# A change to a kernel

A Trainium2 kernel in raw Bass. Each change is traced through the code before it is run; then its result is given, and at the end why.

## The inputs

The reference program's inputs, by name, type and shape:

~~~text
x: float32 [64, 64, 256]
ctx_2048: float32 [64, 64, 256]
mask_Bx1xSxS2_ff0: float32 [64, 1, 64, 64]
mask_BxS2_ik0: int32 [64, 64]
L0_xattn_Wn: float32 [64, 64]
L0_xattn_bn: float32 [64]
L0_xattn_Wm: float32 [64, 64]
L0_xattn_bm: float32 [64]
L0_xattn_Wl: float32 [64, 64]
L0_xattn_bl: float32 [64]
L0_xattn_Wo: float32 [64, 64]
L0_xattn_bo: float32 [64]
L1_xattn_Wq: float32 [256, 256]
L1_xattn_bq: float32 [256]
L1_xattn_Wk: float32 [256, 64]
L1_xattn_bk: float32 [64]
L1_xattn_Wv: float32 [256, 64]
L1_xattn_bv: float32 [64]
L1_xattn_Wo: float32 [256, 256]
L1_xattn_bo: float32 [256]
L1_xattn_gamma: float32 [256]
L1_xattn_beta: float32 [256]
L2_xattn_q_w: float32 [256, 256]
L2_xattn_q_b: float32 [256]
L2_xattn_kv_w: float32 [256, 512]
L2_xattn_kv_b: float32 [512]
L2_xattn_out_w: float32 [256, 256]
L2_xattn_out_b: float32 [256]
L2_xattn_postnorm_w: float32 [256]
L2_xattn_mlp_w1: float32 [256, 1024]
L2_xattn_mlp_b1: float32 [1024]
L2_xattn_mlp_w2: float32 [1024, 256]
L2_xattn_mlp_b2: float32 [256]
L3_xattn_ln1_w: float32 [256]
L3_xattn_ln1_b: float32 [256]
L3_xattn_ln2_w: float32 [256]
L3_xattn_ln2_b: float32 [256]
L3_xattn_maa_x: float32 [256]
L3_xattn_maa_w1: float32 [256, 160]
L3_xattn_maa_w2: float32 [5, 32, 256]
L3_xattn_maa_stack: float32 [1, 5, 256]
L3_xattn_time_decay: float32 [256]
L3_xattn_td_w1: float32 [256, 64]
L3_xattn_td_w2: float32 [64, 256]
L3_xattn_u: float32 [32, 8, 1]
L3_xattn_Wr: float32 [256, 256]
L3_xattn_Wk: float32 [256, 256]
L3_xattn_Wv: float32 [256, 256]
L3_xattn_Wg: float32 [256, 256]
L3_xattn_Wo: float32 [256, 256]
L3_xattn_gn_w: float32 [256]
L3_xattn_gn_b: float32 [256]
L3_xattn_ffn_maa_k: float32 [256]
L3_xattn_ffn_maa_r: float32 [256]
L3_xattn_Wfk: float32 [256, 256]
L3_xattn_Wfr: float32 [256, 256]
L3_xattn_Wfv: float32 [256, 256]
~~~

## The kernel

This version passes the check below. Parts that the changes do not touch are left out, as marked.

~~~python
from contextlib import ExitStack
import concourse.bass as bass
from concourse import mybir
from concourse.alu_op_type import AluOpType as ALU
F32 = mybir.dt.float32
I32 = mybir.dt.int32
ACT = mybir.ActivationFunctionType
X = mybir.AxisListType.X
B, L, E = 64, 64, 256
NB = 8
NP = NB // 2
GROUPS = B // NB
TOK = NB * L
KT = E // 128
KVH, GQ, HD1 = 8, 4, 8
HD2, KEYS = 16, 2 * L
HPT = 128 // HD2
HID = 4 * E
HS = 8
NMIX, DM, DD = 5, 32, 64
# ... lines 21 to 23 left out
def _vector_rows():
    rows, at = {}, 0
# ... lines 26 to 32 left out
def build(nc, a, out):
    with ExitStack() as ctx:
        def sb(name, shape, dt=F32):
            return ctx.enter_context(nc.sbuf_tensor(name, shape, dt))
        sems = {}
        def sig(name):
            if name not in sems:
                sems[name] = ctx.enter_context(nc.semaphore(name))
            return sems[name]
# ... lines 42 to 48 left out
        def fill(pe, ring, tile):
            b = RINGS[ring][turns.get(ring, 0) % len(RINGS[ring])]
            turns[ring] = turns.get(ring, 0) + 1
            n = fills.get(b, 0)
            if n:
                pe.wait_ge(sig(f"bank{b}_free"), n)
            fills[b] = n + 1
            place[tile] = (b, n + 1)
            return banks[b], sig(f"bank{b}_full")
        def take(eng, tile):
            b, n = place[tile]
            eng.wait_ge(sig(f"bank{b}_full"), n)
            return banks[b], sig(f"bank{b}_free")
        def linker(eng, name):
            count = [0]
            def link(ins):
                count[0] += 1
                ins.then_inc(sig(name), 1)
                eng.wait_ge(sig(name), count[0])
            return link
        ident = sb("ident", [128, 128])
        block8 = sb("block8", [128, 16, 8])
        center8 = sb("center8", [128, 128])
        pick = sb("pick", [128, HS, 128])
# ... lines 73 to 82 stand in the diff
        vec = sb("vec", [128, 128])
        def v(name, n=0):
            return vec[:, ROWS[name][0] + n:ROWS[name][0] + n + 1]
        conv = {w: sb(f"conv_{w}", [128, 128]) for w in ("Wn", "Wm", "Wl", "Wo")}
# ... lines 87 to 96 stand in the diff
        maa2 = sb("maa2", [128, NMIX, E])
        td1 = sb("td1", [128, KT, DD])
        td2 = sb("td2", [128, E])
# ... lines 100 to 107 left out
        mask1 = sb("mask1", [128, NB, L])
        mask2 = sb("mask2", [128, NB, KEYS])
        s0 = sb("s0", [128, KT, NB, HS])
        hT = sb("hT", [128, KT, NB, 2, L])
# ... lines 112 to 114 left out
        xh = c0
        xr = sb("xr", [128, NP, E])
        early = sb("early", [128, 11264])
# ... lines 118 to 124 stand in the diff
        late = sb("late", [128, 10856])
        x3 = sb("x3", [128, NP, E])
        edge = sb("edge", [128, 2, KT, NB])
# ... lines 128 to 135 left out
        def cut(t, at, *shape):
            n = 1
            for size in shape:
                n *= size
            flat = t[:, at:at + n]
            if len(shape) == 1:
                return flat
            names = "abcde"[:len(shape)]
            return flat.rearrange(f"p ({' '.join(names)}) -> p {' '.join(names)}",
                                  **{k: size for k, size in zip(names, shape)})
# ... lines 146 to 152 stand in the diff
        mlT = cut(early, 2048, NP, 2, 128)
        mo = cut(early, 3072, NP, E)
# ... lines 155 to 171 stand in the diff
        sx = cut(late, 6208, KT, TOK)
        kP = cut(late, 0, KT, NB, LP)
        vP = cut(late, 1040, KT, NB, LP)
        wP = cut(late, 2080, KT, NB, LP)
        rT = cut(late, 3120, KT, TOK)
        gg = cut(late, 4144, KT, TOK)
        xm = cut(late, 7232, 2, KT, TOK)
        xf = cut(late, 9280, 2, TOK)
# ... lines 180 to 183 left out
        ruk = cut(late, 9832, KT, TOK)
        sq = cut(late, 6192, KT, TOK)
        rgn = cut(late, 7216, KT, TOK)
# ... lines 187 to 215 left out
        def normalize_ahead(dve, link):
# ... lines 217 to 228 left out
            for n in range(2 * NP):
                dst, src = (ch, c0) if n < NP else (xh0, x0)
                nc.vector.tensor_scalar(dst[:, n % NP, :], src[:, n % NP, :], mv[:, n, 0:1], rstd[:, n:n + 1],
                                        ALU.subtract, ALU.mult).then_inc(sig("ahead_ready"), 1)
        new_block()
        with nc.Block() as block:
            @block.gpsimd
            def _(pool):
                link = linker(pool, "pool_step")
# ... lines 238 to 249 stand in the diff
                    pattern = [[-step, shape[0]]] + ([[0, shape[1]]] if len(shape) > 1 else [])
                    up = [[step, shape[0]]] + ([[0, shape[1]]] if len(shape) > 1 else [])
                    link(nc.gpsimd.memset(t, 1.0))
                    link(nc.gpsimd.affine_select(out=t, in_=t, compare_op=ALU.is_ge, fill=0.0, base=0,
                                                 pattern=pattern, channel_multiplier=1))
                    link(nc.gpsimd.affine_select(out=t, in_=t, compare_op=ALU.is_ge, fill=0.0, base=width - 1,
                                                 pattern=up, channel_multiplier=-1))
                band(block8[:, :, :], (16, 8), 8, 8)
                band(hmask[:, :], (HPT,), HD2, HD2)
                band(half[:, :, :], (2, 8), 64, 64)
# ... lines 260 to 267 left out
                for row, name in srcs:
                    r, n = ROWS[row]
                    pool.dma_start(vrows[r:r + n, :], a[name].rearrange("(n p) -> n p", p=128)).then_inc(sig("more_rows_in"), 16)
                r, n = ROWS["maa"]
                pool.dma_start(vrows[r:r + n, :], a[L3 + "maa_stack"].rearrange("o f (n p) -> (o f n) p", p=128)).then_inc(sig("more_rows_in"), 16)
                r, n = ROWS["u"]
                pool.dma_start(vrows[r:r + n, :], a[L3 + "u"].rearrange("h s o -> (h s o)").rearrange("(n p) -> n p", p=128)).then_inc(sig("more_rows_in"), 16)
            @block.sync
            def _(sp):
                sp.wait_ge(sig("zeroed"), 1)
                for w in conv:
                    for h in range(2):
                        sp.dma_start(conv[w][64 * h:64 * h + 64, 64 * h:64 * h + 64], a[f"L0_xattn_{w}"]).then_inc(sig("conv_in"), 16)
                for row, name in (("bn", "L0_xattn_bn"), ("bm", "L0_xattn_bm"), ("bl", "L0_xattn_bl"),
                                  ("bo", "L0_xattn_bo"), ("bk", "L1_xattn_bk")):
                    r = ROWS[row][0]
                    sp.dma_start(vrows[r:r + 1, :].rearrange("o (h c) -> o h c", h=2),
                                 a[name].rearrange("(o n c) -> o n c", o=1, n=1).broadcast_to([1, 2, 64])).then_inc(sig("rows_in"), 16)
                r = ROWS["bq"][0]
                for h in range(2):
# ... lines 288 to 301 stand in the diff
                    sp.dma_start(t[:, :], a[name].rearrange("(o n) -> o n", o=1).broadcast_to([128, E])).then_inc(sig("spread_in"), 16)
                sp.wait_ge(sig("spread_in"), 80)
                sp.sem_inc(sig("spread_all"), 1)
            @block.scalar
            def _(act):
                link = linker(act, "act_step")
                load_ahead(act, 0, lambda: None, lambda: None)
                nc.scalar.preload_act_table_set(LOG_EXP)
# ... lines 310 to 324 stand in the diff
                    act.dma_start(maa2[r:r + 32, f, :], a["L3_xattn_maa_w2"][f]).then_inc(sig("plain_in"), 16)
# ... lines 326 to 332 stand in the diff
                pe.wait_ge(sig("bands"), 1)
                pe.wait_ge(sig("rows_all"), 1)
                pe.wait_ge(sig("more_rows_in"), 16 * (15 + 2))
                t, full = fill(pe, "turn", "vec")
                nc.tensor.transpose(t[:, 0:128], vrows, ident[:, :]).then_inc(full, 1)
                pe.wait_ge(sig("conv_in"), 128)
                t, full = fill(pe, "turn", "conv")
# ... lines 340 to 343 left out
                for n, w in enumerate(SQUARE):
                    t, full = fill(pe, "turn", w)
                    src = cut(early, 512 * n, KT, E)
                    for i in range(KT):
                        for o in range(KT):
                            ins = nc.tensor.transpose(t[:, 256 * i + 128 * o:256 * i + 128 * o + 128],
                                                      src[:, o, 128 * i:128 * i + 128], ident[:, :])
                    ins.then_inc(full, 1)
# ... lines 352 to 363 stand in the diff
                link = linker(dve, "dve_step")
# ... lines 365 to 373 stand in the diff
                normalize_ahead(dve, link)
                t, free = take(dve, "vec")
                link(nc.vector.tensor_copy(vec[:, :], t[:, 0:128]))
                dve.sem_inc(free, 1)
                for w in ("gn_w", "gn_b"):
                    r = ROWS[w][0]
                    nc.vector.tensor_scalar(vec[:, r:r + 2], vec[:, r:r + 2], 0.5, None, ALU.mult)
# ... lines 381 to 384 left out
                t, free = take(dve, "conv")
# ... lines 386 to 388 left out
                for w in SQUARE:
                    t, free = take(dve, w)
                    nc.vector.tensor_copy(wt[w][:, :, :].rearrange("p k n -> p (k n)"), t[:, :]).then_inc(free, 1)
                dve.wait_ge(sig("plain_all"), 1)
# ... lines 393 to 400 stand in the diff
                t, free = take(dve, "row2")
                link(nc.vector.tensor_tensor(row2[:, :], t[:, 0:E], row2[:, :], ALU.add))
                dve.sem_inc(free, 1)
                for t in (row2, row_b2):
                    nc.vector.tensor_tensor(t[:, :], t[:, :], cut(late, 1536, E), ALU.add)
        def clear_all():
            nums = sorted(s.num for s in sems.values())
            with nc.Block() as between:
                @between.gpsimd
                def _(pool):
# ... lines 411 to 422 left out
        due, at = {}, 0.0
# ... lines 424 to 427 left out
        UNITS = 4 * NP
        A1 = U0 + 6
# ... lines 430 to 437 left out
        def group_block(now, before, after):
# ... lines 439 to 449 left out
            with nc.Block() as block:
                @block.sync
                def _(sp):
                    if now is not None:
                        sp.dma_start(mask2[:, :, 0:L].bitcast(I32), mask2_in[now].unsqueeze(0).broadcast_to([128, NB, L])).then_inc(sig("mask2_in"), 16)
                    if before is not None:
                        for k in range(KT):
                            sp.dma_start(s0[:, k, :, :], s0_in[before][k]).then_inc(sig("s0_in"), 16)
                        for n in range(KT * HS):
                            k, j = n // HS, n % HS
                            sp.wait_ge(sig("vP_ready"), k + 1)
                            if n < 3:
                                sp.wait_ge(sig("tanh_g"), KT)
                            else:
                                sp.wait_ge(sig("kv_done"), n - 2)
                            sp.dma_start(vj[:, n % 3, :], vP[j::HS, k, :, :].rearrange("h b t -> h (b t)").unsqueeze(1).broadcast_to(
                                [16, HS, PT])).then_inc(sig(f"vj{n % 3}_in"), 16)
                        sp.wait_ge(sig("out_ready"), NP)
                        sp.dma_start(out_v[before], thn[:, :, :]).then_inc(sig("stored"), 16)
                        sp.wait_ge(sig("stored"), 16)
                @block.tensor
                def _(pe):
                    mm, tr = nc.tensor.matmul, nc.tensor.transpose
                    def product(tile, cols, terms, ring="turn"):
                        t, full = fill(pe, ring, tile)
                        for n, (lhsT, rhs) in enumerate(terms):
                            ins = mm(t[0:lhsT_cols(lhsT), 0:cols], lhsT, rhs, start=n == 0, stop=n == len(terms) - 1)
                        ins.then_inc(full, 1)
                    def flip(tile, src, ring="turn"):
# ... lines 479 to 483 left out
                    def natural(tile, q, lhsT, rhs, ring="turn"):
# ... lines 485 to 489 left out
                    def layer3(stage):
# ... lines 491 to 532 left out
                        elif stage[0] == "scan":
                            n = stage[1] - 3
                            if 0 <= n < KT * HS:
# ... lines 536 to 542 left out
                                mm(t[:, :], pick[:, j, :], rs[:, j % 2, :], start=j == 0, stop=j == HS - 1).then_inc(
# ... lines 544 to 630 left out
                        t, full = fill(pe, "turn", (tile, h))
# ... lines 632 to 700 left out
                    def scores(u):
                        if u < UNITS:
# ... lines 703 to 705 left out
                            side_by_side([("s", u), ("s", u + 1)], 1, lambda n, half: (
                                q1[HALVES[half], p, g:g + 2, :], kbd[HALVES[half], p, :, :]))
                            return
                        b = (u - UNITS) // 2
                        pe.wait_ge(sig("k2_ready"), 2 * (b // 4) + 2)
                        pe.wait_ge(sig("qring_ready"), b + 1)
                        side_by_side([("s", u), ("s", u + 1)], 4, lambda n, half: (
                            qring[HALVES[half], b % 2, n // 2, 2 * (n % 2):2 * (n % 2) + 2, :], k2T[HALVES[half], n // 2, b, :]))
                    def turned(u):
                        pe.wait_ge(sig("exp"), u + 1)
                        t, full = fill(pe, "turn", ("t", u))
                        for n in range(4):
                            ins = tr(t[:, 128 * n:128 * n + 128], soft[:, u % SOFT, 128 * n:128 * n + 128], ident[:, :])
                        ins.then_inc(full, 1)
                    def pair(c):
                        p = c % NP
# ... lines 722 to 744 stand in the diff
                        if unit(i) >= 0 and unit(i) % 2 == 0:
                            scores(unit(i))
                        if unit(i - 3) >= 0:
# ... lines 748 to 754 left out
                    for n in range(HID // 128):
                        product(("u", n), 512, [(w1[:, k, 128 * n:128 * n + 128], xnT[:, :, k, :]) for k in range(KT)])
                        step()
                    for q in range(2):
                        t, full = fill(pe, "turn", ("y2", q))
# ... lines 760 to 769 left out
                def _(act):
                    link = linker(act, "act_step")
                    af = nc.scalar.activation
# ... lines 773 to 777 left out
                    def rsqrt(dst, src, eps, scale, name):
                        tables(LOG_EXP)
                        link(af(dst, src, ACT.Ln, bias=eps[:, :], scale=scale))
                        af(dst, dst, ACT.Exp, scale=-0.5).then_inc(sig(name), 1)
                    def batches(ap):
                        return ap.rearrange("p (b l) -> p b l", l=L)
                    def drain(tile, dst, src, func, name, **kw):
# ... lines 785 to 788 left out
                    def layer3(stage):
# ... lines 790 to 808 left out
                        elif stage == "decay":
# ... lines 810 to 812 left out
                            for k in range(KT):
                                af(wP[:, k, :, 1:LP], wP[:, k, :, 1:LP], ACT.Exp, scale=-1.0).then_inc(sig("wP_ready"), 1)
# ... lines 815 to 828 left out
                        elif stage == "center":
                            for k in range(KT):
                                t, free = take(act, (stage, k))
                                af(ogT[:, k, :], t[:, :], ACT.Identity).then_inc(sig("oc_ready"), 1)
# ... lines 833 to 835 left out
                        elif stage == "variance":
                            tables(LOG_EXP)
                            for k in range(KT):
                                drain((stage, k), rgn[:, k, :], whole, ACT.Ln, "var_read", bias=eps5[:, :], scale=1.0 / HS)
                            for k in range(KT):
                                af(rgn[:, k, :], rgn[:, k, :], ACT.Exp, scale=-0.5).then_inc(sig("rgn_ready"), 1)
# ... lines 842 to 848 left out
                        elif stage == "ffn k":
                            for k in range(KT):
                                drain((stage, k), kkT[:, k, :], whole, ACT.Relu, "fk_read")
                            for k in range(KT):
                                af(kkT[:, k, :], kkT[:, k, :], ACT.Square).then_inc(sig("kk_ready"), 1)
# ... lines 854 to 886 left out
                    def exps(u):
                        tables(LOG_EXP, TANH)
                        act.wait_ge(sig("sub"), u + 1)
                        af(soft[:, u % SOFT, :], soft[:, u % SOFT, :], ACT.Exp).then_inc(sig("exp"), 1)
                    def turned(u):
                        t, free = take(act, ("t", u))
                        if u < UNITS:
                            g = 2 * (u // 2 % 2)
                            ins = af(pT1[:, (u // 4) % 2, :, u % 2, g:g + 2, :], t[:, :].rearrange("p (j g l) -> p j g l", j=4, g=2), ACT.Identity)
                        else:
                            ins = af(pT2[:, (u // 2) % 4, u % 2].rearrange("p h j l -> p (h j l)"), t[:, :], ACT.Identity)
                        ins.then_inc(sig("pT_ready"), 1)
                        act.wait_ge(sig("pT_ready"), u + 1)
# ... lines 900 to 910 stand in the diff
                            r = slice(2 * h, 2 * h + 2)
                            if i == 4 * h + 11:
                                drain(("x1T", h), x1T[:, h].rearrange("p k n b l -> p (k n b l)"), lambda t: t[:, :], ACT.Identity, "x1T_ready")
                            if i == A1 + 8 * h + 15:
                                act.wait_ge(sig("stats1_ready"), h + 1)
                                rsqrt(rstd[:, r], mv[:, r, 1], eps6, 1.0, "rstd1_ready")
                            if i == A1 + 8 * h + 17:
                                t, free = take(act, ("lT", h))
                                for k in range(KT):
                                    ins = af(hT[:, k, 4 * h:4 * h + 4, 1, :], batches(t[:, 256 * k:256 * k + 256]), ACT.Identity,
# ... lines 921 to 923 left out
                            if i == A1 + 8 * h + 19:
# ... lines 925 to 932 left out
                            if i == A2 + 8 * h + 17:
                                t, free = take(act, ("xnT", h))
                                for k in range(KT):
                                    af(xnT[:, h, k, :], t[:, 256 * k:256 * k + 256], ACT.Identity, scale=v("post", k)).then_inc(sig("xnT_ready"), 1)
                                act.wait_ge(sig("xnT_ready"), KT * (h + 1))
                                act.sem_inc(free, 1)
                    for i in range(END):
# ... lines 940 to 944 left out
                        if 1 <= i < U0 + 1:
                            act.wait_ge(sig("rden0_ready"), i)
                            s = soft[:, (i - 1) % SOFT, 256:512]
                            af(s, s, ACT.Identity, scale=rden0[:, i - 1, 1:2]).then_inc(sig("p0b_ready"), 1)
# ... lines 949 to 968 left out
                def _(dve):
                    link = linker(dve, "dve_step")
                    tt, ts, stt = nc.vector.tensor_tensor, nc.vector.tensor_scalar, nc.vector.scalar_tensor_tensor
# ... lines 972 to 986 left out
                    def normalize(dst, src, m, r, name):
                        for p in range(NP):
                            ts(dst[:, p, :], src[:, p, :], m[:, p, 0:1], r[:, p:p + 1], ALU.subtract, ALU.mult).then_inc(sig(name), 1)
                    def layer3(stage):
                        def mix(n, f):
                            if n:
                                filled({1: "maaB", 2: "td", 3: ("k", 1), 4: ("v", 1)}[n])
                            for k in range(KT):
# ... lines 995 to 998 left out
                                tt(batches(m), batches(m), xaP[:, k, :, 1:LP], ALU.add).then_inc(sig("xm_ready"), 1)
                        def scan(n):
# ... lines 1001 to 1004 left out
                            nc.vector.tensor_tensor_scan(sj[:, n % 2, :], wP[:, k, :, :].rearrange("p b t -> p (b t)"), aj[:, n % 2, :], 0.0,
                                                         ALU.mult, ALU.add).then_inc(sig("sj_ready"), 1)
                        def read(n):
# ... lines 1008 to 1015 left out
                            tt(batches(rs[:, n % 2, :]), batches(rT[:, k, :]),
                               sj[:, n % 2, :].rearrange("p (b t) -> p b t", t=LP)[:, :, 0:L], ALU.mult).then_inc(sig("rs_ready"), 1)
                        def heads(k):
# ... lines 1019 to 1027 left out
                        elif stage == "shift":
                            dve.wait_ge(sig("edge3_ready"), 1)
                            for k in range(KT):
# ... lines 1031 to 1033 left out
                                stt(out=batches(xm[:, 0, k, :]), in0=s, scalar=v("maa_x", k), in1=xaP[:, k, :, 1:LP],
                                    op0=ALU.mult, op1=ALU.add).then_inc(sig("x1m_ready"), 1)
# ... lines 1036 to 1038 left out
                        elif stage == "r u k":
# ... lines 1040 to 1043 left out
                            for k in range(KT):
                                link(stt(out=gg[:, k, :], in0=gg[:, k, :], scalar=1.0, in1=ruk[:, k, :], op0=ALU.add, op1=ALU.mult))
                                stt(out=batches(ruk[:, k, :]), in0=batches(rT[:, k, :]), scalar=v("u", k),
                                    in1=kP[:, k, :, 1:LP], op0=ALU.mult, op1=ALU.mult).then_inc(sig("ruk_ready"), 1)
# ... lines 1048 to 1061 left out
                        elif stage == "gate":
                            for k in range(KT):
# ... lines 1064 to 1067 left out
                                tt(ogT[:, k, :], ogT[:, k, :], gg[:, k, :], ALU.mult).then_inc(sig("ogT_ready"), 1)
# ... lines 1069 to 1078 left out
                        elif stage == "shift 2":
                            dve.wait_ge(sig("edge4_ready"), 1)
                            for k in range(KT):
# ... lines 1082 to 1084 left out
                                for dst, name in ((xk2, "k"), (xr2, "r")):
                                    stt(out=batches(dst[:, k, :]), in0=s, scalar=v(f"ffn_{name}", k), in1=xcP[:, k, :, 1:LP],
                                        op0=ALU.mult, op1=ALU.add).then_inc(sig(f"x{name}2_ready"), 1)
                        elif stage == "ffn v":
                            for q in range(2):
# ... lines 1090 to 1094 left out
                                stt(out=th, in0=th, scalar=0.5, in1=flat(x4[:, 2 * q:2 * q + 2, :]),
                                    op0=ALU.mult, op1=ALU.add).then_inc(sig("out_ready"), 2)
# ... lines 1097 to 1114 left out
                    def layer0(i):
                        if i < U0:
                            t, _ = take(dve, ("s0", i))
# ... lines 1118 to 1144 left out
                    def masked(u):
# ... lines 1146 to 1148 left out
                        if u == UNITS:
                            dve.wait_ge(sig("mask2_ready"), 1)
                        mask, segs, n = (mask1[:, 2 * (u // 4) + u % 2, :], KVH, L) if u < UNITS else (mask2[:, (u - UNITS) // 2, :], 4, KEYS)
                        stt(out=cuts(u, soft[:, u % SOFT, :]), in0=cuts(u, t[:, :]), scalar=HD1 ** -0.5 if u < UNITS else 1.0 / HD2,
                            in1=mask.unsqueeze(1).broadcast_to([128, segs, n]), op0=ALU.mult, op1=ALU.add).then_inc(free, 1)
                    def largest(u):
                        b, k = place["s", u]
                        dve.wait_ge(sig(f"bank{b}_free"), k)
                        nc.vector.tensor_reduce(seg_max[:, u % SOFT, 0:KVH if u < UNITS else 4], cuts(u, soft[:, u % SOFT, :]),
                                                X, ALU.max).then_inc(sig("max"), 1)
                    def one_query(b):
                        if b >= 2:
                            filled(("s", UNITS + 2 * b - 3))
# ... lines 1162 to 1173 stand in the diff
                        t, free = take(dve, ("out", c))
                        p = c % NP
                        dve.wait_ge(sig("xr_ready"), c + 1)
                        link(tt(xr[:, p, :], t[:, 0:E], xr[:, p, :], ALU.add))
                        dve.sem_inc(free, 1)
                        dve.sem_inc(sig("x_added"), 1)
                    def normalized(i):
                        for h in range(2):
                            if i == A1 + 8 * h + 16:
                                dve.wait_ge(sig("rstd1_ready"), h + 1)
                                for p in (2 * h, 2 * h + 1):
                                    ts(xh[:, p, :], xr[:, p, :], mv[:, p, 0:1], rstd[:, p:p + 1], ALU.subtract, ALU.mult).then_inc(sig("xh1_ready"), 1)
                            if i == A2 + 8 * h + 16:
                                dve.wait_ge(sig("rstd2_ready"), h + 1)
                                for p in (2 * h, 2 * h + 1):
                                    ts(xh[:, p, :], xr[:, p, :], rstd[:, p:p + 1], None, ALU.mult).then_inc(sig("xh2_ready"), 1)
                    def between(i):
                        if i == U0 + 2:
                            t, free = take(dve, "k1")
                            link(ts(kT1[:, :, :].rearrange("p n s -> p (n s)"), t[:, 0:256], v("bk"), None, ALU.add))
                            dve.sem_inc(free, 1)
                            dve.sem_inc(sig("kT1_ready"), 1)
                        if i == U0 + 6:
                            t, free = take(dve, "v1")
# ... lines 1198 to 1204 stand in the diff
                            r = slice(2 * h, 2 * h + 2)
                            if i == 4 * h + 12:
                                t, free = take(dve, ("q1", h))
                                link(tt(q1[:, r, :, :], t[:, :].rearrange("p (g n l) -> p n g l", g=GQ, n=2),
                                        bq_rows.unsqueeze(1).unsqueeze(3).broadcast_to([128, 2, GQ, L]), ALU.add))
                                dve.sem_inc(free, 1)
                                dve.sem_inc(sig("q1_ready"), 1)
                            if i == A1 + 8 * h + 15:
                                moments([xr[:, p, :] for p in (2 * h, 2 * h + 1)], stats[:, r, :], mv[:, r, :], "stats1_ready")
                            if i == A1 + 8 * h + 18:
                                t, free = take(dve, ("q2", h))
                                for k in range(KT):
                                    ins = ts(q2T[:, k, 4 * h:4 * h + 4, :], batches(t[:, 256 * k:256 * k + 256]), v("q_b", k), None, ALU.add)
                                link(ins)
                                dve.sem_inc(free, 1)
# ... lines 1220 to 1226 stand in the diff
                            for b in range(2):
                                one_query(b)
                    for i in range(END):
# ... lines 1230 to 1256 left out
                def _(pool):
                    link = linker(pool, "pool_step")
                    tt, ts = nc.gpsimd.tensor_tensor, nc.gpsimd.tensor_scalar
                    def layer3(stage):
                        def products(n):
# ... lines 1262 to 1268 left out
                            tt(aj[:, n % 2, :], kP[:, k, :, :].rearrange("p b t -> p (b t)"), vj[:, n % 3, :], ALU.mult).then_inc(sig("kv_done"), 1)
# ... lines 1270 to 1302 left out
                    for i in range(END):
                        step()
                        if i < U0:
                            pool.wait_ge(sig("rden0_ready"), i + 1)
                            s = soft[:, i % SOFT, 0:256]
                            ts(s, s, rden0[:, i, 0:1], None, ALU.mult).then_inc(sig("p0_ready"), 1)
                        if unit(i) >= 0:
                            subtract(unit(i))
                        for p in range(NP):
                            if i == U0 + 2 + p:
                                pool.wait_ge(sig("kT1_ready"), 1)
                                tt(kbd[:, p, :, :], kT1[:, p, :].unsqueeze(1).broadcast_to([128, KVH, L]),
                                   kvmask[:, :].unsqueeze(2).broadcast_to([128, KVH, L]), ALU.mult).then_inc(sig("kbd_ready"), 1)
                            if i == U0 + 5 + p:
                                pool.wait_ge(sig("x1_ready"), p + 1)
                                tt(xr[:, p, :], x0[:, p, :], row1[:, :], ALU.add).then_inc(sig("xr_ready"), 1)
                            if i == A1 + 8 * (p // 2) + 17:
                                pool.wait_ge(sig("xh1_ready"), p + 1)
                                link(tt(x0[:, p, :], xh[:, p, :], row_gamma[:, :], ALU.mult))
                                tt(xr[:, p, :], x0[:, p, :], row2[:, :], ALU.add).then_inc(sig("xr_ready"), 1)
# ... lines 1323 to 1328 stand in the diff
                            ts(m, m.bitcast(I32), 0, MASKED, ALU.is_equal, ALU.mult).then_inc(sig("mask2_ready"), 1)
                    for _ in range(2 + HID // 128):
# ... lines 1331 to 1339 left out
        with nc.Fori(1, GROUPS - 1) as turn:
            group_block(turn, turn - 1, turn + 1)
# ... lines 1342 to 1344 left out
def kernel(**inputs):
# ... lines 1346 to 1350 left out
    for name, value in inputs.items():
        value = np.ascontiguousarray(value)
# ... lines 1353 to 1358 left out
~~~

## The check

Each version is built for the chip and then run in the instruction-level simulator with its race detector on. The run must end, and the outputs must be finite and agree with the reference within bounds. A version can fail by a data race, a semaphore race, a deadlock, NaN or inf, wrong values, a read of memory that it has not written, or a refusal by the build. The simulator fills memory that was never written with NaN and refuses most reads of bytes that still belong to an earlier tile.

## Change 1, to the kernel above

~~~diff
--- before.py
+++ after.py
@@ -73,10 +73,9 @@
         kvmask = sb("kvmask", [128, KVH])
         hmask = sb("hmask", [128, HPT])
         hmask4 = sb("hmask4", [128, HPT // 2])
-        parity = sb("parity", [128, 2])
         half = sb("half", [128, 2, 8])
-        ones2 = sb("ones2", [128, 32])
-        ones32 = sb("ones32", [128, 32])
+        ones2 = sb("ones2", [128, 48])
+        ones32 = sb("ones32", [128, 48])
         eps5 = sb("eps5", [128, 1])
         eps6 = sb("eps6", [128, 1])
         ROWS, NROWS = _vector_rows()
@@ -87,10 +86,10 @@
         wq1 = sb("wq1", [128, KT, GQ, 64])
         wk1 = sb("wk1", [128, KT, KVH * HD1])
         wv1 = sb("wv1", [128, KT, KVH * HD1])
-        wo1 = sb("wo1", [128, GQ, E])
+        wo1 = sb("wo1", [128, 2, E])
         wq2 = sb("wq2", [128, KT, E])
         wkv2 = sb("wkv2", [128, KT, 2 * E])
-        wo2 = sb("wo2", [128, KT, 2, E])
+        wo2 = sb("wo2", [128, KT, E])
         w1 = sb("w1", [128, KT, HID])
         w2 = sb("w2", [128, HID // 128, E])
         maa1 = sb("maa1", [128, KT, NMIX * DM])
@@ -118,7 +117,7 @@
         soft_ring = sb("soft_ring", [128, SOFT, 512])
         qring = sb("qring", [128, 2, KT, HPT // 2, L])
         seg_max = sb("seg_max", [128, SOFT, 8])
-        vbd = sb("vbd", [128, NB, 4, 32])
+        vbd = sb("vbd", [128, NB, 4, 48])
         den0 = sb("den0", [128, 2 * NP, 2])
         rden0 = sb("rden0", [128, 2 * NP, 2])
         nmax0 = sb("nmax0", [128, 2 * NP, 2])
@@ -146,7 +145,7 @@
         vrows = early[:, 8192:8320]
         soft = soft_ring[:, :, :]
         bq_rows = vec[:, ROWS["bq"][0]:ROWS["bq"][0] + GQ]
-        ch = cut(early, 7168, NP, E)
+        ch = cut(early, 8192, NP, E)
         xh0 = cut(early, 6144, NP, E)
         mn = cut(early, 1024, NP, E)
         mm0 = cut(early, 4096, NP, E)
@@ -155,17 +154,19 @@
         pT0 = cut(early, 6144, 2, 2, 2, 2, 128)
         pT1 = cut(early, 0, 2, 4, 2, GQ, L)
         pT2 = cut(early, 0, 4, 2, KT, 2, 128)
-        attended = cut(early, 6144, 2, 4, 2 * L)
-        over = cut(early, 7168, 2, 512)
+        attended = cut(early, 6144, 2, 2, 2 * L)
+        over = cut(early, 6656, 2, 256)
         kT1 = cut(early, 0, NP, L)
         kbd = cut(early, 4096, NP, KVH, L)
         x1T = cut(early, 8192, 2, KT, 2, 2, L)
         q1 = cut(early, 9216, NP, GQ, L)
         k2T = cut(early, 4096, KT, NB, KEYS)
-        q2T = cut(early, 8192, KT, NB, L)
-        v2 = cut(early, 9216, NB, E)
+        q2T = cut(early, 7168, KT, NB, L)
+        v2 = cut(early, 8192, NB, E // 32, 48)
+        v2_flat = v2[:, :, :, :].rearrange("p b h n -> p (b h) n")
+        v2_heads = v2_flat.rearrange("p h (s d) -> p h s d", d=HD2)[:, :, 0:3:2, :]
         gT = cut(early, 0, HID // 128, TOK)
-        xnT = cut(early, 8192, 2, KT, TOK // 2)
+        xnT = cut(early, 7168, 2, KT, TOK // 2)
         PT = NB * LP
         xh3 = cut(late, 3120, NP, E)
         xaP = cut(late, 5168, KT, NB, LP)
@@ -238,12 +239,13 @@
                 link(nc.gpsimd.memset(vrows, 0.0))
                 for w in conv.values():
                     nc.gpsimd.memset(w[:, :], 0.0)
-                for t in (wo1, maa2, td2, vbd, pick):
+                for t in (maa2, td2, vbd, pick, ones2):
                     nc.gpsimd.memset(t[:, :] if len(t.shape) == 2 else t[tuple([slice(None)] * len(t.shape))], 0.0)
                 nc.gpsimd.memset(eps5[:, :], 1e-5)
                 nc.gpsimd.memset(eps6[:, :], 1e-6)
-                nc.gpsimd.memset(ones32[:, :], 1.0)
-                nc.gpsimd.memset(ones2[:, :], 1.0)
+                nc.gpsimd.memset(ones32[:, 0:16], 1.0)
+                nc.gpsimd.memset(ones32[:, 16:32], 0.0)
+                nc.gpsimd.memset(ones32[:, 32:48], 1.0)
                 link(nc.gpsimd.memset(mask2[:, :, :], 0.0))
                 pool.sem_inc(sig("zeroed"), 1)
                 def band(t, shape, step, width):
@@ -288,14 +290,15 @@
                     sp.dma_start(vrows[r:r + GQ, 64 * h:64 * h + 64].rearrange("g (k d) -> g k d", d=HD1),
                                  a["L1_xattn_bq"].rearrange("(k g d) -> g k d", g=GQ, d=HD1)).then_inc(sig("rows_in"), 16)
                 r = ROWS["bv"][0]
-                sp.dma_start(vrows[r:r + 1, :].rearrange("o (j e) -> o j e", e=32)[:, :, 0:16],
-                             a["L1_xattn_bv"].rearrange("(o j e) -> o j e", o=1, e=16)).then_inc(sig("rows_in"), 16)
+                for s in range(2):
+                    sp.dma_start(vrows[r:r + 1, :].rearrange("o (j e) -> o j e", e=32)[:, :, 16 * s:16 * s + 16],
+                                 a["L1_xattn_bv"].rearrange("(o j e) -> o j e", o=1, e=16)).then_inc(sig("rows_in"), 16)
                 with nc.allow_non_contiguous_dma(reason="interleaved biases"):
                     for row, s in (("k_b", 0), ("v_b", 1)):
                         r, n = ROWS[row]
                         sp.dma_start(vrows[r:r + n, :].unsqueeze(2),
                                      a["L2_xattn_kv_b"].rearrange("(n p s) -> s n p", p=128, s=2)[s].unsqueeze(2)).then_inc(sig("rows_in"), 16)
-                sp.wait_ge(sig("rows_in"), 16 * (5 + 2 + 1 + 2))
+                sp.wait_ge(sig("rows_in"), 16 * (5 + 2 + 2 + 2))
                 sp.sem_inc(sig("rows_all"), 1)
                 for t, name in ((row1, "L1_xattn_bo"), (row2, "L2_xattn_out_b"), (row_b2, "L2_xattn_mlp_b2"),
                                 (row_gamma, "L1_xattn_gamma"), (cut(late, 1536, E), "L1_xattn_beta")):
@@ -310,15 +313,17 @@
                 act.wait_ge(sig("zeroed"), 1)
                 for n, w in enumerate(SQUARE):
                     act.dma_start(cut(early, 512 * n, KT, E), a[f"L3_xattn_{w}"].rearrange("(k p) n -> p k n", p=128)).then_inc(sig("square_in"), 16)
-                act.dma_start(cut(late, 0, KT, E), a["L2_xattn_out_w"].rearrange("(k p) n -> p k n", p=128)).then_inc(sig("plain_in"), 16)
+                act.dma_start(wo2[:, :, :], a["L2_xattn_out_w"].rearrange("(k p) n -> p k n", p=128)).then_inc(sig("plain_in"), 16)
                 for t, name in ((cut(late, 512, KT, E), "L1_xattn_Wq"), (wk1, "L1_xattn_Wk"), (wv1, "L1_xattn_Wv"), (wq2, "L2_xattn_q_w"),
                                 (wkv2, "L2_xattn_kv_w"), (w1, "L2_xattn_mlp_w1"), (w2, "L2_xattn_mlp_w2"),
                                 (maa1, "L3_xattn_maa_w1"), (td1, "L3_xattn_td_w1")):
                     act.dma_start(t[:, :, :], a[name].rearrange("(k p) n -> p k n", p=128)).then_inc(sig("plain_in"), 16)
                 for j in range(4):
-                    for k in range(2):
-                        act.dma_start(wo1[32 * j + 8 * k:32 * j + 8 * k + 8, :, :],
-                                      a["L1_xattn_Wo"].rearrange("(k g d) n -> k d g n", g=GQ, d=HD1)[2 * j + k]).then_inc(sig("plain_in"), 16)
+                    for s in range(2):
+                        for k in range(2):
+                            r = 32 * j + 16 * s + 8 * k
+                            act.dma_start(wo1[r:r + 8, :, :], a["L1_xattn_Wo"].rearrange("(k g d) n -> k d g n", g=GQ, d=HD1)[
+                                2 * j + k][:, 2 * s:2 * s + 2, :]).then_inc(sig("plain_in"), 16)
                 act.dma_start(maa2[:, 0, :][0:32], a["L3_xattn_maa_w2"][0]).then_inc(sig("plain_in"), 16)
                 for f in range(1, NMIX):
                     r = 32 * (f % 4)
@@ -326,7 +331,7 @@
                 act.dma_start(td2[64:64 + DD, :], a["L3_xattn_td_w2"]).then_inc(sig("plain_in"), 16)
                 deviations_ahead(act, link)
                 act.wait_ge(sig("mask1_in"), 32)
-                act.wait_ge(sig("plain_in"), 16 * (1 + 9 + 8 + 5 + 1))
+                act.wait_ge(sig("plain_in"), 16 * (1 + 9 + 16 + 5 + 1))
                 act.sem_inc(sig("plain_all"), 1)
             @block.tensor
             def _(pe):
@@ -352,12 +357,12 @@
                 pe.wait_ge(sig("plain_all"), 1)
                 pe.wait_ge(sig("bias_spread"), 1)
                 t, full = fill(pe, "turn", "row1")
-                for g in range(GQ):
-                    ins = nc.tensor.matmul(t[:, 0:E], cut(late, 1024, 3, 128)[:, 0, :], wo1[:, g, :], start=g == 0, stop=g == GQ - 1)
+                for g in range(2):
+                    ins = nc.tensor.matmul(t[:, 0:E], cut(late, 1024, 3, 128)[:, 0, :], wo1[:, g, :], start=g == 0, stop=g == 1)
                 ins.then_inc(full, 1)
                 t, full = fill(pe, "turn", "row2")
                 for k in range(KT):
-                    ins = nc.tensor.matmul(t[:, 0:E], cut(late, 1024, 3, 128)[:, 1 + k, :], cut(late, 0, KT, E)[:, k, :], start=k == 0, stop=k == KT - 1)
+                    ins = nc.tensor.matmul(t[:, 0:E], cut(late, 1024, 3, 128)[:, 1 + k, :], wo2[:, k, :], start=k == 0, stop=k == KT - 1)
                 ins.then_inc(full, 1)
             @block.vector
             def _(dve):
@@ -365,9 +370,8 @@
                 dve.wait_ge(sig("bands"), 1)
                 flat8 = block8[:, :, :].rearrange("p a b -> p (a b)")
                 nc.vector.tensor_tensor(kvmask[:, :], block8[:, 0:8, 0], block8[:, 8:16, 0], ALU.add)
-                nc.vector.tensor_reduce(parity[:, :], hmask[:, :].rearrange("p (j h) -> p h j", h=2), X, ALU.add)
                 nc.vector.tensor_tensor(hmask4[:, :], hmask[:, 0:HPT // 2], hmask[:, HPT // 2:HPT], ALU.add)
-                nc.vector.tensor_copy(ones2[:, 0:16], half[:, :, :].rearrange("p a b -> p (a b)"))
+                nc.vector.tensor_copy(ones2[:, 16:32], half[:, :, :].rearrange("p a b -> p (a b)"))
                 link(nc.vector.scalar_tensor_tensor(out=center8[:, :], in0=flat8, scalar=-1.0 / HS, in1=ident[:, :], op0=ALU.mult, op1=ALU.add))
                 for j in range(HS):
                     nc.vector.tensor_copy(pick[:, j, :].rearrange("p (h j) -> p h j", j=HS)[:, :, j], block8[:, :, j])
@@ -393,8 +397,6 @@
                 for k in range(KT):
                     nc.vector.tensor_copy(wq1[:, k, :, :].rearrange("p g (h d) -> p h g d", d=HD1),
                                           cut(late, 512, KT, KVH, GQ, HD1)[:, k])
-                    for h in range(2):
-                        nc.vector.tensor_scalar(wo2[:, k, h, :], cut(late, 0, KT, E)[:, k, :], parity[:, h:h + 1], None, ALU.mult)
                 dve.wait_ge(sig("spread_all"), 1)
                 t, free = take(dve, "row1")
                 nc.vector.tensor_tensor(row1[:, :], t[:, 0:E], row1[:, :], ALU.add).then_inc(free, 1)
@@ -722,23 +724,28 @@
                         pe.wait_ge(sig("pT_ready"), 4 * c + 4)
                         if c >= NP:
                             pe.wait_ge(sig("v2_ready"), p + 1)
-                        for kind, ones in (("total", ones2 if c < NP else ones32), ("value", None)):
-                            t, full = fill(pe, "turn", (kind, c))
+                            pe.wait_ge(sig("v2_zero"), 1)
+                        t, full = fill(pe, "turn", ("attended", c))
+                        for value in range(2):
                             for b in range(2):
-                                for j in range(4):
-                                    if c < NP:
-                                        ins = mm(t[32 * j:32 * j + 32, 256 * b:256 * b + 256], vbd[:, 2 * p + b, j, :] if ones is None else ones[:, :],
-                                                 pT1[:, p % 2, j, b, :, :], start=True, stop=True)
-                                        continue
-                                    for h in range(2):
-                                        at = 256 * b + 128 * h
-                                        ins = mm(t[32 * j:32 * j + 32, at:at + 128],
-                                                 v2[:, 2 * p + b, 128 * h + 32 * j:128 * h + 32 * j + 32] if ones is None else ones[:, :],
-                                                 pT2[:, (2 * p + b) % 4, j // 2, h, j % 2, :], start=True, stop=True)
-                            ins.then_inc(full, 1)
+                                at = 256 * value + 128 * b
+                                if c < NP:
+                                    for s in range(2):
+                                        for j in range(4):
+                                            heads = vbd[:, 2 * p + b, j, :] if value else ones2[:, :]
+                                            ins = mm(t[32 * j:32 * j + 32, at:at + 128], heads[:, 16 - 16 * s:48 - 16 * s],
+                                                     pT1[:, p % 2, j, b, 2 * s:2 * s + 2, :], start=s == 0, stop=s == 1)
+                                    continue
+                                for h in range(2):
+                                    for s in range(2):
+                                        for j in range(4):
+                                            heads = v2[:, 2 * p + b, 4 * h + j, :] if value else ones32[:, :]
+                                            ins = mm(t[32 * j:32 * j + 32, at + 64 * h:at + 64 * h + 64], heads[:, 16 * s:16 * s + 32],
+                                                     pT2[:, (2 * p + b) % 4, j // 2, h, j % 2, 64 * s:64 * s + 64], start=s == 0, stop=s == 1)
+                        ins.then_inc(full, 1)
                     def project(c):
                         pe.wait_ge(sig("at_ready"), c + 1)
-                        product(("out", c), E, [(attended[:, c % 2, n, :], wo1[:, n, :] if c < NP else wo2[:, n // 2, n % 2, :]) for n in range(4)])
+                        product(("out", c), E, [(attended[:, c % 2, n, :], wo1[:, n, :] if c < NP else wo2[:, n, :]) for n in range(2)])
                     for i in range(END):
                         step()
                         layer0(i)
@@ -900,11 +907,10 @@
                         act.sem_inc(free, 1)
                     def totals(c):
                         tables(LOG_EXP)
-                        t, free = take(act, ("total", c))
+                        t, _ = take(act, ("attended", c))
                         if c >= 2:
                             act.wait_ge(sig("at_ready"), c - 1)
-                        link(af(over[:, c % 2, :], t[:, :], ACT.Ln))
-                        act.sem_inc(free, 1)
+                        link(af(over[:, c % 2, :], t[:, 0:256], ACT.Ln))
                         af(over[:, c % 2, :], over[:, c % 2, :], ACT.Exp, scale=-1.0).then_inc(sig("over_ready"), 1)
                     def between(i):
                         for h in range(2):
@@ -1162,12 +1168,12 @@
                         tt(qring[:, b % 2, :, :, :], q2T[:, :, b, :].unsqueeze(2).broadcast_to([128, KT, HPT // 2, L]),
                            hmask4[:, :].unsqueeze(1).unsqueeze(3).broadcast_to([128, KT, HPT // 2, L]), ALU.mult).then_inc(sig("qring_ready"), 1)
                     def divide(c):
-                        t, free = take(dve, ("value", c))
+                        t, free = take(dve, ("attended", c))
                         dve.wait_ge(sig("over_ready"), c + 1)
                         if c >= 2:
                             filled(("out", c - 2))
-                        link(tt(attended[:, c % 2].rearrange("p g (b l) -> p b g l", b=2), t[:, :].rearrange("p (b g l) -> p b g l", b=2, g=4),
-                                over[:, c % 2, :].rearrange("p (b g l) -> p b g l", b=2, g=4), ALU.mult))
+                        link(tt(attended[:, c % 2].rearrange("p g (b l) -> p b g l", b=2), t[:, 256:512].rearrange("p (b g l) -> p b g l", b=2, g=2),
+                                over[:, c % 2, :].rearrange("p (b g l) -> p b g l", b=2, g=2), ALU.mult))
                         dve.sem_inc(free, 1)
                         dve.sem_inc(sig("at_ready"), 1)
                     def add(c):
@@ -1198,7 +1204,7 @@
                             for b in range(2):
                                 for h in range(2):
                                     src = t[64 * b:64 * b + 64, 0:256].rearrange("p (n j h d) -> p h n j d", n=NP, h=2, d=HD1)[:, h]
-                                    ins = nc.vector.tensor_copy(vbd[64 * h:64 * h + 64, b::2, :, 8 * h:8 * h + 8], src)
+                                    ins = nc.vector.tensor_copy(vbd[64 * h:64 * h + 64, b::2, :, 16 + 8 * h:24 + 8 * h], src)
                             link(ins)
                             dve.sem_inc(free, 1)
                         for h in range(2):
@@ -1220,7 +1226,7 @@
                             if i == A1 + 8 * h + 20:
                                 for p in (2 * h, 2 * h + 1):
                                     t, free = take(dve, ("v2", p))
-                                    link(nc.vector.tensor_copy(v2[:, 2 * p:2 * p + 2, :].rearrange("p b n -> p (b n)"), t[:, :]))
+                                    link(nc.vector.tensor_copy(v2_heads[:, 16 * p:16 * p + 16, :, :], t[:, :].rearrange("p (h s d) -> p h s d", s=2, d=HD2)))
                                     dve.sem_inc(free, 1)
                                     dve.sem_inc(sig("v2_ready"), 1)
                         if i == A2 - 1:
@@ -1323,6 +1329,8 @@
                             if i == A2 + 8 * (p // 2) + 17:
                                 pool.wait_ge(sig("xh2_ready"), p + 1)
                                 tt(xr[:, p, :], x0[:, p, :], row_b2[:, :], ALU.add).then_inc(sig("xr3_ready"), 1)
+                        if i == A1 + UNITS:
+                            nc.gpsimd.memset(v2_flat[:, :, 16:32], 0.0).then_inc(sig("v2_zero"), 1)
                         if i == A1:
                             pool.wait_ge(sig("mask2_in"), 16)
                             m = mask2[:, :, 0:L]
~~~

### Trace

1. The diff in order.
 - `parity` goes; `ones2`, `ones32` become 48 wide.
 - `wo1` becomes [128,2,E], `wo2` [128,KT,E], `vbd` 48 wide.
 - In `early`: `ch` 7168→8192, `attended` halved, `over` at 6656, `q2T` and `xnT` at 7168, `v2` at 8192 with 48-wide heads, plus views `v2_flat`, `v2_heads`.
 - Pool setup memsets change (`wo1` and `ones2`/`ones32` handling).
 - `bv` is loaded twice per row; the `rows_in` target becomes 16*11.
 - `out_w` is loaded straight into `wo2`; `wo1` gets 16 DMAs; the `plain_in` target changes.
 - `row1` and `row2` matmuls take the new shapes.
 - DVE setup loses `parity` and the `wo2` scaling; `ones2` columns move.
 - `pair` uses one bank, `("attended", c)`; `project` has two terms.
 - `totals`, `divide`, the `vbd` copy and the `v2` copy follow; Pool gains a memset with `v2_zero`.

2. Setup constants. `ones2` is zeroed and then columns 16:32 are written by DVE after `bands`; `ones32` has all of 0:16, 16:32 and 32:48 written. For s=0, `ones2[:, 16:48]` gives half, zero; for s=1, `[:, 0:32]` gives zero, half. `vbd` gets 16+8h to 24+8h, so the same shift holds. Every byte read has a writer.

3. `wo1` loses its memset: is any row unwritten? r = 32j+16s+8k: the first is 0, a middle one (j=1,s=1,k=0) is 48, the last is 96+16+8=120 up to 128. All 128 rows are covered, with two g values each. `plain_in`: 1+9+16+5+1 = 32 DMAs, as counted. `rows_in`: 5+2+2+2 = 11, matching. Both close.

4. Accumulation in `pair`. In one bank, for column range `at`, quadrant j receives s=0 with `start=True` and then s=1 with `start=False`; between them only other quadrants j are written. The Trainium skill (PSUM) says a `first_mm` clears the bank's bits only on the quadrants the matmul writes, so no open sum in quadrant j is cleared. The next range's s=0 clears bits of a range that is already complete. Columns: value 1, b 1, h 1 gives 256+128+64=448 to 512. In bounds.

5. Does the single bank get freed early, or read by two engines at once? ACT's `totals` takes it and no longer increments free; its `Ln` is linked, then `Exp` increments `over_ready`. DVE's `divide` waits `over_ready` c+1 before reading, then does the one `sem_inc(free, 1)`. One fill, one free, and ACT's read precedes DVE's. Closed by that wait.

6. `v2` views. 8*8*48=3072, so `v2` ends at 8192+3072=11264, exactly the size of `early`. `v2_heads` picks blocks 0 and 2 of three; the copy for p covers heads 16p to 16p+16, shape [128,16,2,16] on both sides, 512 elements. The last p=3 covers 48 to 64. Pool's memset fills columns 16:32, disjoint from the copies. `pe.wait_ge(sig("v2_zero"), 1)` orders the reader. The memset also covers the former bytes of `x1T` (8192) and `q1` (9216 to 10240). With UNITS=16 it comes at A1+16; `unit` is left out, so the exact distance to the last such call, `scores(14)`, is not shown. Pool's `subtract(unit(i))` runs in the iterations before it and needs scores already made, which points to order.

7. `attended`: 2*2*128=512, so 6144 to 6656; `over` 2*256 gives 6656 to 7168; `q2T` and `xnT` each take 1024, 7168 to 8192. They meet without overlap. SBUF falls: `wo1` and `wo2` give back 512 fp32 each, while `vbd` takes 512 more.

8. `ch` in the setup block. `ch = cut(early, 8192, NP, E)` spans 4*256 columns, 8192 to 9216. The unchanged line right above the changed views says `vrows = early[:, 8192:8320]`. Tile p=0 of `ch` is columns 8192 to 8448, so it contains all 128 columns of `vrows`. At the old offset 7168 it ended at 8192 and touched none of them. Are both live together?

9. Users of `vrows`. Pool memsets it before `zeroed`. SP and Pool then DMA biases into its rows, counted on `rows_in` and `more_rows_in`. PE waits `rows_all` and `more_rows_in` 16*17, then runs `nc.tensor.transpose(t[:, 0:128], vrows, ident[:, :])`, signalling the bank's full semaphore. That signal says that `vrows` has been read.

10. Writer of `ch` in the same block. DVE runs `normalize_ahead(dve, link)` first and only afterwards `t, free = take(dve, "vec")`, which waits on the transpose. Inside, n=0 writes `ch[:, 0, :]` from `c0` with `mv` and `rstd`, over all 128 partitions. Its printed inputs come from the statistics and from ACT's `deviations_ahead`, which follows ACT's own DMA issues. Lines 217 to 228 are left out, but neither the inputs shown nor the old layout, in which `ch` and `vrows` were disjoint, calls for a wait on the bias rows or the transpose.

11. Can another chain order them? DVE's `bands` wait covers Pool's memsets and bands. ACT waits `zeroed` before issuing its weight loads. Neither follows SP's `rows_in` DMAs, Pool's `more_rows_in` DMAs or PE's transpose. So the DVE write at 8192 to 8320 is unordered against DMA writes and the PE read of the same bytes. If the DVE write lands before the transpose, bias rows turn into normalized activations; if after, a later row DMA could damage `ch`. A data race either way.

12. The remaining places: the `wo2` DMA and the `row2` matmul are ordered by `plain_all`; `project` reads two terms of `attended`, as `divide` writes them. No cycle of waits appears, and operand engines stay legal (Pool touches only SBUF).

13. Forecast: the accumulation, the counts and the shared bank hold. The relocation of `ch` onto `vrows` is met in the very first block on any schedule the detector examines, because no printed wait orders the two. The wrong values it could cause come after the race is reported. The version is expected to fail by a data race in the setup block; the doubt is the omitted body of `normalize_ahead`.

Verdict before the run: it fails with a data race (chance of passing: 8 in 100).

### Result

The version failed with a data race.

~~~text
RaceCondition: Single-core race (core 0)
WRITE(early) without proper synchronization with prior op READ(early) which is PE instruction #1, but this WRITE is only synchronized with PE instructions through #0.
Prior Instruction I-204 :  PE Matmult wait:S[more_rows_in]>=272 out=[dt.float32@bank2_set:[[512, 128], [1, 128]]] in=[dt.float32@ident_set:[[128, 128], [1, 128]], dt.float32@early_set+8192:[[11264, 128], [1, 128]]] start_tensor_calc=True stop_tensor_calc=True is_transpose=True tile_size=(128, 128) tile_position=(0, 0)  update:S[bank2_full]++1
Current Instruction I-295 : DVE TensorScalarPtr wait:S[rstd0_ready]>=1 out=[dt.float32@early_set+8192:[[11264, 128], [1, 256]]] in=[dt.float32@c0_set:[[1024, 128], [1, 256]], dt.float32@mv_set:[[16, 128], [1, 1]], dt.float32@rstd_set:[[8, 128], [1, 1]]] op0=AluOpType.subtract reverse0=False op1=AluOpType.mult reverse1=False apply_transpose=False is_tensor_scalar_addr=False is_scalar_tensor_tensor=False is_tensor_tensor_scan=False negate_second_output=False  update:S[ahead_ready]++1
~~~

## Trying a fix

Steps 8 to 11 found it: PE I-204 transposes `vrows` at early+8192, 128 columns, while DVE I-295 writes `ch[:, 0, :]` there, 256 columns, waiting only for `rstd0_ready`. `vrows` needs other bytes; 7168 to 7296, vacated by `ch`, keeps the new layout and adds no wait.

~~~diff
--- before.py
+++ after.py
@@ -143,5 +143,5 @@
             return flat.rearrange(f"p ({' '.join(names)}) -> p {' '.join(names)}",
                                   **{k: size for k, size in zip(names, shape)})
-        vrows = early[:, 8192:8320]
+        vrows = early[:, 7168:7296]
         soft = soft_ring[:, :, :]
         bq_rows = vec[:, ROWS["bq"][0]:ROWS["bq"][0] + GQ]
~~~

`xh0` ends at 7168 and `ch` starts at 8192, so `vrows` meets neither during setup. The old `ch` already used 7168 to 8192 there, which makes a left-out user unlikely; `q2T` and `xnT` come in later blocks. No count or total changes. The remaining risk is a hidden second fault in the group blocks, likely at the `v2` memset over `x1T` and `q1`, or at the moved `ch`. Chance of passing: 85 in 100.

The patched version passed the check.

The run confirms that moving `vrows` to 7168 to 7296 removes the race, and the second fault feared in the forecast did not show; the patched version was not run on a chip. The patch cures the fault and gives up nothing of the change. "`vrows` needs other bytes" is too strong: a DVE wait for the transpose ahead of the `ch` writes would also order them. That no left-out line uses those bytes was a guess.

## Why change 1 failed

The rule, that a write needs an ordering after a prior read of the same bytes, comes from the message. In the passing kernel DVE also called `normalize_ahead` before `take(dve, "vec")`; only the layout protected the lines, as `ch` ended where `vrows` began.

A chip could be harmed: the Trainium skill's architecture overview calls unsynced concurrent access to one memory a real hazard. If the write lands after a row's DMA and before the transpose, `vec` receives activations in place of that row's biases.

The trace in hindsight. The forecast before the run was right, by the true cause. Steps 8 to 11 decided it.

Step 11 has one false clause: "if after, a later row DMA could damage `ch`". The transpose first waits for `rows_all` and all 17 `more_rows_in` DMAs (272), so none remains after it; a row DMA could damage `ch` only if the DVE write came before that DMA. The clause before it is too broad: a DVE write before the transpose turns a bias row into activations only if that row's DMA has already landed; otherwise the DMA puts the bias back.

Step 10 rested on the left-out body of `normalize_ahead`; the message settles that doubt, since it finds the write not synchronized with the transpose. Step 6 left the distance to the last `scores` open, `unit` being left out; the patched version keeps that code and passed the simulator.

To carry over. When a view of a shared scratch buffer is moved, list every other view of the new columns that is live in the same block, the unchanged ones included, and check that the earlier use of each shared byte is ordered before the later one. Where the moved write is the later one, a wait that follows it on its queue does not hold it back.
